# A change to a kernel

A Trainium2 kernel in raw Bass. Each change is traced through the code before it is run; then its result is given, and at the end why.

## The inputs

The reference program's inputs, by name, type and shape:

~~~text
x: float32 [4096, 128]
adj: float32 [4096, 4096]
L0_gnn_kernel: float32 [128, 128]
L0_gnn_bias: float32 [128]
L0_gnn_beta: float32 [4096]
L1_gnn_H_v: float32 [128, 1]
L2_gnn_W: float32 [128, 256]
L2_gnn_b: float32 [128]
L3_gnn_Wq: float32 [128, 128]
L3_gnn_bq: float32 [128]
L3_gnn_Wk: float32 [128, 128]
L3_gnn_bk: float32 [128]
L3_gnn_Wv: float32 [128, 128]
L3_gnn_bv: float32 [128]
L3_gnn_Ws: float32 [128, 128]
L3_gnn_bs: float32 [128]
L3_gnn_Wb: float32 [384, 1]
~~~

## The kernel

This version passes the check below. Parts that the changes do not touch are left out, as marked.

~~~python
from contextlib import ExitStack
import numpy as np
import concourse.bass as bass
from concourse import mybir
F32 = mybir.dt.float32
BF16 = mybir.dt.bfloat16
F16 = mybir.dt.float16
I32 = mybir.dt.int32
ALU = mybir.AluOpType
ACT = mybir.ActivationFunctionType
AX = mybir.AxisListType
P = 128
N = 4096
T = N // P
# ... lines 15 to 18 left out
MQ = T // NQ
SEEN = 2 * (NQ - 1)
H = 4
C = P // H
NC = N // P
QC = 4
QW = QC * P
HALF = QC // 2
# ... lines 27 to 45 stand in the diff
LOW = 0.1 * NEG
SCALE = float(np.float32(1.0) / np.float32(np.sqrt(C)))
def build(nc, x, adj_rows, k0, b0, beta, hv, w2, b2, wq, bq, wkvs, bkvs, wb, out, h1_table, h2_table, kv_table,
          adj_table, mask_table):
    ctx = ExitStack()
    with ctx:
        def sb(name, shape, dt=F32):
            return ctx.enter_context(nc.sbuf_tensor(name, shape, dt))
# ... lines 54 to 60 stand in the diff
        lnw = sb("lnw", [P, 4, T])
        ident = sb("ident", [P, P])
# ... lines 63 to 66 left out
        b0_bc = sb("b0_bc", [P, P])
        b2_bc = sb("b2_bc", [P, P])
# ... lines 69 to 76 stand in the diff
        hT = sb("hT", [P, 2, P])
        aggT = sb("aggT", [P, BW])
        totals = sb("totals", [P, T + 1, 1])
        rden = sb("rden", [P, T, 1])
# ... lines 81 to 87 stand in the diff
        iota_c = iota_s[:, 0:NC, :]
        iota_r = sb("iota_r", [P, T], F16)
# ... lines 90 to 92 left out
        iota_j = sb("iota_j", [P, TB, NP])
        row0 = sb("row0", [P, T])
        seen = sb("seen", [P, 2, TB, T])
        flag = sb("flag", [P, TB, T], BF16)
# ... lines 97 to 102 stand in the diff
        slot = sb("slot", [P, TB, T], F16)
        chunk = sb("chunk", [P, TB, T], F16)
        present = sb("present", [P, TB, NC])
        more = sb("more", [P, TB, NP])
        ends4 = sb("ends4", [P, TB])
        last_end = sb("last_end", [P, 1])
        quads = sb("quads", [P, TB])
# ... lines 110 to 119 stand in the diff
        qdiag = sb("qdiag", [P, 3, P])
        quad_tile = sb("quad_tile", [P, 3 * P], I32)
# ... lines 122 to 124 left out
        adj_flat = sb("adj_flat", [P, FLAT * QC], I32)
        pairs = sb("pairs", [P, 2 * NB + 1], I32)
        ring = work[:, 0:4 * 4096].rearrange("p (q m n) -> p q m n", q=NQ, m=MQ)
        selfterm = work[:, 16384:20480].rearrange("p (t f) -> p t f", t=T)
        degp = work[:, 20480:22528].rearrange("p (q n) -> p q n", q=NQ)
        half_sum = work[:, 16384:18432].rearrange("p (m n) -> p m n", m=MQ // 2)
        quarter_sum = work[:, 18432:19456].rearrange("p (m n) -> p m n", m=MQ // 4)
# ... lines 132 to 138 stand in the diff
        ac = work[:, 0:2048].rearrange("p (b c n) -> p b c n", b=NBUF, c=QC)
        hg1 = work[:, 2048:4112].rearrange("p (b c f) -> p b c f", b=NBUF, c=QC)
        hg2 = work[:, 2048:4096].rearrange("p (b c f) -> p b c f", b=NBUF, c=QC)
        kvg = work[:, 2048:6144].rearrange("p (b c f) -> p b c f", b=NBUF, c=QC)
# ... lines 143 to 146 left out
        eT = work[:, 12800:14848].rearrange("p (c h n) -> p c h n", c=QC, h=H)
        kT = work[:, 14848:15360]
        ring2 = work[:, 4112:4112 + 4 * 4096].rearrange("p (q m n) -> p q m n", q=NQ, m=MQ)
        aggT2 = work[:, 20496:20496 + BW]
# ... lines 151 to 157 stand in the diff
        fin = work[:, 8704:12800].rearrange("p (v t f) -> p v t f", v=4, t=FT)
# ... lines 159 to 166 stand in the diff
        iotas = sem("iotas")
# ... lines 168 to 181 left out
        pads = sem("pads")
# ... lines 183 to 189 stand in the diff
        qv_done = sem("qv_done")
# ... lines 191 to 193 left out
        ac_full = {k: [sem(f"ac_full{k}_{b}") for b in range(NBUF)] for k in (1, 2, 3)}
        hg_full = {k: [sem(f"hg_full{k}_{b}") for b in range(NBUF)] for k in (1, 2, 3)}
        link_a = sem("link_a")
        link_e = {k: sem(f"link_e{k}") for k in (1, 2, 3)}
# ... lines 198 to 218 left out
        s_read = sem("s_read")
# ... lines 220 to 229 stand in the diff
        cst = sem("cst")
# ... lines 231 to 239 left out
        post_done = {k: sem(f"post_done{k}") for k in (1, 2, 3)}
# ... lines 241 to 258 left out
        link_ln = sem("link_ln")
# ... lines 260 to 265 stand in the diff
                return
            eng.wait_ge(s, value)
        def settle(eng):
            eng.nop(nofuse=True)
        def each_tile(eng, body, n=T):
# ... lines 271 to 275 left out
        def overlapped(eng, head, tail, lead=1, n=T):
# ... lines 277 to 289 left out
        def rows_stored(eng, k, t, b):
# ... lines 291 to 306 stand in the diff
                for b in range(NBUF):
                    body(Quad(i, b))
# ... lines 309 to 331 stand in the diff
            return eng.value_load(table[0:1, bass.ds(q, 1)], min_val=0, max_val=most)
        class Link:
            def __init__(self, dve, s, per, turn=0):
                self.dve, self.s, self.per, self.base, self.n = dve, s, per, per * turn, 0
            def __call__(self, ins):
                self.n += 1
                assert self.n <= self.per
                ins.then_inc(self.s, 1)
                self.dve.wait_ge(self.s, self.base + self.n)
                settle(self.dve)
            def end(self):
                assert self.n == self.per, self.n
# ... lines 344 to 347 left out
        def _(sp):
            sp.dma_start(x_sb[:, :, :], x.rearrange("(t p) f -> p t f", p=P)).then_inc(x_full, 16)
# ... lines 350 to 358 left out
            for j, (w, b) in enumerate(zip(wkvs, bkvs)):
                sp.dma_start(wkvs_sb[:, j * P:(j + 1) * P], w).then_inc(ld, 16)
                sp.dma_start(bkvs_bc[:, j * P:(j + 1) * P],
                             b.rearrange("(a f) -> a f", a=1).to_broadcast([P, P])).then_inc(ld, 16)
# ... lines 363 to 378 left out
            def store_rows(k):
# ... lines 380 to 382 left out
                with sp.Fori(0, T // TB) as i:
                    for b in range(TB):
                        sp.wait_ge(ready, TB * i + b + 1)
                        rows = table[0:N, :].rearrange("(p m) f -> p m f", p=P)[:, bass.ds(TB * i + b, 1), :]
                        got = h_sb[:, TB * i + b, :] if k == 2 else row[:, b, :]
                        sp.dma_start(rows.rearrange("p m f -> p (m f)"), got).then_inc(row_stored[b], 16)
            def adj_read(eng, k, q):
                if k == 3:
                    eng.wait_ge(s_read, H * q + 1)
                else:
                    s, n = {1: (lgT_ready, 1), 2: (pv_done[2], 2)}[k]
# ... lines 394 to 399 stand in the diff
                        t = quad_value(sp, quad_tile, q, T)
                        sp.dma_start(mk[:, b, :], mask_table[bass.ds(q * P, P), :]).then_inc(ac_full[k][b], 16)
                        sp.dma_start(qs[:, b, :], qT[:, bass.ds(t * P, P)]).then_inc(ac_full[k][b], 16)
                        return
                    sp.dma_start(ac[:, b, :, :], adj_table[bass.ds(q * P + P, P), :]
                                 .rearrange("p (c n) -> p c n", c=QC)).then_inc(ac_full[k][b], 16)
                def store_mask(g):
                    sp.wait_ge(mk_ready, g.q + 3)
                    settle(sp)
                    sp.dma_start(mask_table[bass.ds(g.q * P, P), :], mk[:, g.b, :]).then_inc(mk_stored[g.b], 16)
                def mask_stored(g):
                    sp.wait_ge(mk_stored[g.b], 16 * (g.turn + 1))
                    settle(sp)
# ... lines 413 to 424 stand in the diff
                    sp.wait_ge(mk_ready, end.q + 3)
                    for n in range(NBUF - 1):
# ... lines 427 to 434 stand in the diff
            last = sp.value_load(pairs[0:1, 2 * NB:2 * NB + 1], min_val=1, max_val=QUADS // 2)
            for n in range(BEHIND):
                sp.dma_start(adj_table[bass.ds(last * (2 * P) + (n + 3) * P, P), :].rearrange("p (c n) -> p c n", c=QC),
                             zeros[:, :].rearrange("p (a n) -> p a n", a=1).to_broadcast([P, QC, P])).then_inc(pads, 16)
# ... lines 439 to 443 left out
            sp.wait_ge(link_e[1], 1)
            for b in range(NBUF - 1):
                sp.wait_ge(hg_full[1][b], 16 * QC * (Quad(0, b).turn + 1))
# ... lines 447 to 451 left out
            sp.wait_ge(post_done[3], T + 1)
# ... lines 453 to 459 stand in the diff
        @block.gpsimd
        def _(pool):
            for s in primed:
                pool.sem_inc(s, 1)
            nc.gpsimd.iota(iota_s[:, :, :], [[1, P], [0, T]], 0, 0, True).then_inc(iotas, 1)
            nc.gpsimd.iota(iota_r[:, :], [[1, T]], -N // 2, T, True).then_inc(iotas, 1)
            nc.gpsimd.iota(iota_n[:, :], [[P, NC]], 0, 1, True).then_inc(iotas, 1)
            nc.gpsimd.iota(iota_j[:, :, :], [[0, TB], [QW, NP]], 0, 0, True).then_inc(iotas, 1)
# ... lines 468 to 477 stand in the diff
            nc.gpsimd.memset(ident[:, :], 0.0).then_inc(cst, 1)
# ... lines 479 to 484 left out
            nc.gpsimd.memset(node_flat[:, :], N).then_inc(padded, 1)
            nc.gpsimd.memset(adj_flat[:, :], ZERO_ROW).then_inc(padded, 1)
            nc.gpsimd.memset(ag[:, :, :, :], 0.0).then_inc(padded, 1)
            pool.wait_ge(padded, 3)
            def store_half(i, h):
                pool.dma_start(adj_table[bass.ds((2 * i + h // 2) * P + P, P), h % 2 * HALF * P:(h % 2 + 1) * HALF * P]
                               .rearrange("p (c n) -> p c n", c=HALF), ag[:, h, :, :]).then_inc(ag_stored[h], 16)
            for h in range(3):
                spare = (QUADS + BEHIND + 3 + h // 2) * P
                pool.dma_start(adj_table[spare:spare + P, h % 2 * HALF * P:(h % 2 + 1) * HALF * P]
                               .rearrange("p (c n) -> p c n", c=HALF), ag[:, h, :, :]).then_inc(ag_stored[h], 16)
            for n in range(2):
# ... lines 497 to 512 stand in the diff
            def gather_pair(i):
# ... lines 514 to 522 left out
            with pool.Fori(0, 2 * NB) as n:
# ... lines 524 to 526 left out
                end = pool.value_load(pairs[0:1, bass.ds(n + 1, 1)], min_val=1, max_val=QUADS // 2)
# ... lines 528 to 533 left out
            for h in range(3):
                pool.wait_ge(ag_stored[h], 16 * last + 32)
                settle(pool)
            pool.wait_ge(ag_stored[3], 16 * last + 32)
            settle(pool)
            pool.sem_inc(ag_all, 1)
# ... lines 540 to 595 stand in the diff
                act.wait_ge(var_ready, k + 1)
                nc.scalar.activation(lnw[:, 3, :], lnw[:, 2, :], ACT.Sqrt).then_inc(std_ready, 1)
                act.wait_ge(ln_ready, k + 1)
                def relu(t, b):
                    if k in (2, 3):
                        wait(act, tr_done, T * (k - 2) + t - 3)
                    if k == 1:
                        wait(act, mean_done, t - 3)
                        rows_stored(act, k, t, b)
                    to = h_sb[:, t, :] if k == 0 else h_t[:, b, 0:P]
                    nc.scalar.activation(to, x_sb[:, t, :], ACT.Relu, bias=nmean[:, bass.ds(t, 1)],
                                         scale=rstd[:, bass.ds(t, 1)]).then_inc(ht_ready[k], 1)
                def features(t, b):
                    act.wait_ge(tr_done, T * (k - 2) + t + 1)
                    wait(act, proj_done, T * (k - 2) + t - 1)
                    nc.scalar.activation(hT[:, b % 2, :], ps[:, b % 2, 0:P], ACT.Copy).then_inc(hT_ready, 1)
# ... lines 612 to 632 left out
            def see(nb, b):
                act.wait_ge(flag_ready, nb + 1)
                for q in range(NQ - 1):
                    act.wait_ge(slot_full[q], 16 * nb + 16)
                    for half in range(2):
                        act.wait_ge(slot_seen, SEEN * nb + 2 * q + half + 1)
                        settle(act)
                        for m in range(MQ // 2 * half, MQ // 2 * (half + 1)):
                            for t in range(TB):
                                ins = nc.scalar.activation(unread[:, m % (MQ // 2) * TB + t, :],
                                                           ring[:, q, m, t * P:(t + 1) * P], ACT.Abs,
                                                           accum_out=seen[:, b, t, q * MQ + m:q * MQ + m + 1])
# ... lines 645 to 647 left out
                for t in range(TB):
                    ins = nc.scalar.activation(hbeta[:, t, :], h_sb[:, nb * TB + t, :], ACT.Copy,
                                               scale=beta_sb[:, bass.ds(nb * TB + t, 1)])
# ... lines 651 to 656 left out
            def exps1(g):
# ... lines 658 to 662 left out
                nc.scalar.activation(e1[:, b % 2, :], ps[:, b % 2, :], ACT.Exp, bias=nbest[:, b:b + 1],
                                     accum_out=part[:, b:b + 1]).then_inc(e_ready[1], 1)
            def mask1(g):
                act.wait_ge(mk_free, g.q + 1)
                nc.scalar.activation(mk[:, g.b, :], ps[:, g.b % 2, :], ACT.Relu, bias=half_neg[:, 0:1],
                                     scale=-1.0).then_inc(mk_ready, 1)
# ... lines 669 to 703 left out
            def exps3(g, heads):
                q, b = g.q, g.b
                act.wait_ge(mx_ready[3], q + 2)
                wait(act, pv_read[3], q)
                for h in heads:
                    nc.scalar.activation(e[:, b % 2, h, :], e[:, b % 2, h, :], ACT.Exp, bias=nbest3[:, b, h:h + 1],
                                         scale=SCALE, accum_out=part3[:, b, h:h + 1]).then_inc(e_ready[3], 1)
            def turned3(g, c):
                act.wait_ge(eT_done[3], QC * g.q + c + 2)
                act.wait_ge(pv_done[3], g.q + 2)
                nc.scalar.activation(eT[:, c, :, :], ps[:, 5, :].rearrange("p (h n) -> p h n", h=H),
                                     ACT.Copy).then_inc(eT_out[3], 1)
            def outputs3(g):
                act.wait_ge(pv_done[3], g.q + 3)
                act.wait_ge(o_done, g.q + 1)
                nc.scalar.activation(outT[:, :], ps[:, 7, 0:P], ACT.Copy).then_inc(oT_out, 1)
# ... lines 720 to 729 left out
            keys(Quad(0, 1))
            exps3(Quad(0, 0), range(H))
            rescale(Quad(0, 0))
            turned3(Quad(0, 0), 0)
# ... lines 734 to 754 stand in the diff
            def row_stats(k, nb):
                for j in range(TB):
                    ins = nc.vector.bn_stats(stats[:, TB * nb + j, :], x_sb[:, TB * nb + j, :])
# ... lines 758 to 777 left out
            def node_terms(k):
                def score(t, b):
                    dve.wait_ge(ht_ready[1], t + 1)
                    wait(dve, post_done[1], t)
                    nc.vector.tensor_tensor_reduce(out=junk, in0=h_t[:, b, 0:P], in1=hv_bc[:, :], scale=1.0,
                                                   scalar=0.0, op0=ALU.mult, op1=ALU.add,
                                                   accum_out=h_t[:, b, P:P + 1]).then_inc(post_done[1], 1)
                def products(t, b):
                    dve.wait_ge(proj_done, T * (k - 2) + t + 1)
                    bank = 2 + b % 2
                    if k == 3:
                        rows_stored(dve, k, t, b)
                    if k == 2:
                        nc.vector.tensor_copy(h_sb[:, t, :], ps[:, bank, P:2 * P])
# ... lines 792 to 798 stand in the diff
                return seen[:, bass.ds(nb % 2, 1), :, :].rearrange("p a t m -> p (a t) m")
# ... lines 800 to 846 left out
            def lists(nb, j):
                n = nb * TB + j
                link = Link(dve, link_l, 1, n)
                begin = dve.value_load(bounds[0:1, bass.ds(n, 1)], min_val=0, max_val=QUADS - NP)
# ... lines 851 to 861 left out
            def number_quads():
# ... lines 863 to 865 left out
                tile, begin = (qval[:, n, :] for n in range(2))
# ... lines 867 to 873 left out
                for n, (v, table) in enumerate(((tile, quad_tile), (first, quad_first))):
                    if n:
                        dve.wait_ge(qv_done, n)
                    for c in range(3):
                        ins = nc.vector.tensor_scalar(qdiag[:, c, :], ident[:, :], v[:, c:c + 1], None, ALU.mult)
                    ins.then_inc(qv_ready, 1)
                    dve.wait_ge(qv_done, n + 1)
# ... lines 881 to 887 stand in the diff
                link.end()
                nc.vector.tensor_copy(stepsi[:, :], steps[:, :]).then_inc(tables_ready, 1)
                dve.wait_ge(tables_ready, 1)
            def reduce_slot(nb, q):
                dve.wait_ge(slot_full[q], 16 * nb + 16 if not isinstance(nb, int) else 16 * (nb + 1))
# ... lines 893 to 941 left out
                row_stats(0, nb)
# ... lines 943 to 949 stand in the diff
            halves = qdiag[:, 0, 0:2 * NC]
            link(nc.vector.tensor_tensor(halves, ident[:, 0:2 * NC], ident[:, 2 * NC:4 * NC], ALU.add))
            nc.vector.tensor_tensor(sel[:, :], halves[:, 0:NC], halves[:, NC:2 * NC], ALU.add)
            link(nc.vector.tensor_scalar(row0[:, :], row0[:, :], 0.5 * N * TB, 1.0 / TB, ALU.add, ALU.mult))
# ... lines 954 to 1037 left out
            nc.vector.tensor_scalar(hmean, ps[:, 6, 0:P], 1.0 / N, None, ALU.mult).then_inc(post_done[1], 1)
            dve.wait_ge(post_done[1], T + 1)
            nc.vector.memset(sm[:, 3:3 + NBUF], 0.0)
            nc.vector.memset(totals[:, :, :], 1.0)
            nc.vector.tensor_copy(acc, hmean.rearrange("p (a f) -> p a f", a=1)
                                  .to_broadcast([P, T + 1, P])).then_inc(state_reset[1], 1)
# ... lines 1044 to 1047 left out
            end = Quad(each_quad(dve, step1), 0)
            dve.wait_ge(e_ready[1], end.q + 3)
# ... lines 1050 to 1053 left out
            node_terms(2)
# ... lines 1055 to 1065 stand in the diff
            def add_block(nb):
                rows = acc[:, TB * nb:TB * nb + TB, :]
# ... lines 1068 to 1076 left out
            dve.wait_ge(dense_read, DB)
            with dve.Fori(0, T // FT) as i:
                link = Link(dve, link_e[2], 1, i)
                tiles = bass.ds(FT * i, FT)
# ... lines 1081 to 1086 left out
            dve.wait_ge(stat_done2, T // FT + 1)
# ... lines 1088 to 1092 left out
            def scores(g):
# ... lines 1094 to 1098 left out
                for h in range(H):
                    dve.wait_ge(s_done, H * q + h + 2)
                    settle(dve)
                    nc.vector.tensor_tensor_reduce(out=e[:, b % 2, h, :], in0=ps[:, 1 + h, :], in1=mk[:, b, :], scale=1.0,
                                                   scalar=capped3[:, b, h:h + 1], op0=ALU.subtract, op1=ALU.max,
                                                   accum_out=best3[:, b, h:h + 1]).then_inc(s_read, 1)
            def maxima3(g):
# ... lines 1106 to 1109 left out
                nc.vector.tensor_scalar(nbest3[:, b, :], best3[:, b, :], -SCALE, None, ALU.mult).then_inc(mx_ready[3], 1)
                nc.vector.tensor_scalar(capped3[:, (b + 1) % NBUF, :], best3[:, b, :], cap[:, bass.ds(q + 1, 1)], None,
                                        ALU.min).then_inc(cap_ready, 1)
            def turned3(g, c):
                dve.wait_ge(eT_done[3], QC * g.q + c + 2)
# ... lines 1115 to 1134 left out
            def finish3():
                link = Link(dve, link_e[3], FIN_LINKS)
                def out_of(i):
                    return fin[:, i, :, :]
                def zeds(i):
# ... lines 1140 to 1168 stand in the diff
                scores(g.ahead(2))
# ... lines 1170 to 1184 stand in the diff
            turned3(Quad(0, 0), 1)
            end = Quad(each_quad(dve, step3), 0)
            dve.wait_ge(e_ready[3], H * end.q + H + 3)
            settle(dve)
            finish3()
        @block.tensor
# ... lines 1191 to 1197 stand in the diff
                    pe.wait_ge(ht_ready[1], t + 1)
                    mm(ps[:, 6, 0:P], ones[:, :], h_t[:, b, 0:P], start=isinstance(t, int) and t == 0,
                       stop=False).then_inc(mean_done, 1)
                def turn(t, b):
                    pe.wait_ge(ht_ready[k], t + 1)
                    wait(pe, hT_ready, T * (k - 2) + t - 1)
                    nc.tensor.transpose(ps[:, b % 2, 0:P], h_t[:, b, 0:P], ident[:, :]).then_inc(tr_done, 1)
                def multiply(t, b):
                    pe.wait_ge(hT_ready, T * (k - 2) + t + 1)
                    wait(pe, post_done[k], t - 1)
                    rows, bank = hT[:, b % 2, :], 2 + b % 2
                    if k == 2:
# ... lines 1210 to 1216 stand in the diff
                    each_tile(pe, add_rows)
                else:
                    overlapped(pe, turn, multiply)
            def places(nb):
# ... lines 1221 to 1224 left out
                mm(ps[:, 5, 256:384], ones_b[:, :], flags, start=True, stop=True).then_inc(place_done, 1)
# ... lines 1226 to 1234 left out
            def fold(nb, j):
                pe.wait_ge(list_out, nb * TB + j + 1)
                mm(ps[:, 7 if j % 2 else 3, P:P + NC], quarters[:, j % 2, :], sel[:, :], start=True, stop=True).then_inc(fold_done, 1)
# ... lines 1238 to 1360 left out
            def scores(g):
# ... lines 1362 to 1365 left out
                for h in range(H):
                    rows = slice(C * h, C * h + C)
# ... lines 1368 to 1430 left out
~~~

## The check

Each version is built for the chip and then run in the instruction-level simulator with its race detector on. The run must end, and the outputs must be finite and agree with the reference within bounds. A version can fail by a data race, a semaphore race, a deadlock, NaN or inf, wrong values, a read of memory that it has not written, or a refusal by the build. The simulator fills memory that was never written with NaN and refuses most reads of bytes that still belong to an earlier tile. The race detector takes semaphore waits and drains, with what follows from them, as order. Queue order serves between TensorE's matmuls and transposes, except in the row-tile case below; on another engine it does not order a compute instruction's write after an earlier compute instruction's read, whatever the distance. It also counts as data races, when nothing orders them, two engines on one PSUM bank and 32-partition quadrant, reads included; two matmuls from different row tiles of one tiling mode into one bank and quadrant; and two Pool instructions in which different Q7 cores both read or both write the same 16 partitions, the cores being counted from each operand's start partition. A wait on an engine's compute instruction covers its earlier compute instructions. Most reads of SBUF or PSUM bytes last written under another tensor's name are refused, padding included.

## Change 1, to the kernel above

~~~diff
--- before.py
+++ after.py
@@ -27,19 +27,20 @@
 NP = N // QW
 QUADS = T * NP
 NBUF = 4
+NBUF2 = 4
 STEPS = -(-QUADS // NBUF)
 BEHIND = 2 * (NBUF - 1)
 FLAT = QUADS + 2 * NBUF
 ZERO_ROW = NB * P * T * TB
 DB = 3
 DT = DB * TB
-FIXED = (T - DT) // NBUF - 1
+FIXED = (T - DT) // NBUF2 - 1
 EARLY = 2 * MQ
-EACH = (DB * T - EARLY) // (FIXED * NBUF)
-MOST2 = (T - DT) * NP // NBUF
+EACH = (DB * T - EARLY) // (FIXED * NBUF2)
+MOST2 = (T - DT) * NP // NBUF2
 FT = 8
 GROUPS = T // FT
-FIN_LINKS = 1 + 7 * GROUPS
+FIN_LINKS = 1 + 4 * GROUPS
 EPS = 1e-5
 NEG = -1e30
 HIGH = 1e30
@@ -54,7 +55,8 @@
         def sem(name):
             return ctx.enter_context(nc.semaphore(name))
         x_sb = sb("x_sb", [P, T, P])
-        h_sb = sb("h_sb", [P, T, P])
+        h_wide = sb("h_wide", [P, T, P + 1])
+        h_sb = h_wide[:, :, 0:P]
         stats = sb("stats", [P, T, 6])
         rstd = sb("rstd", [P, T])
         nmean = sb("nmean", [P, T])
@@ -69,8 +71,8 @@
         beta_sb = sb("beta_sb", [P, T])
         wq_sb = sb("wq_sb", [P, P])
         bq_sb = sb("bq_sb", [P, 1])
-        wkvs_sb = sb("wkvs_sb", [P, 3 * P])
-        bkvs_bc = sb("bkvs_bc", [P, 3 * P])
+        wkvs_sb = sb("wkvs_sb", [P, 3 * P + 1])
+        bkvs_bc = sb("bkvs_bc", [P, 3 * P + 1])
         wb_bc = sb("wb_bc", [P, 3 * P])
         hv_bc = sb("hv_bc", [P, P])
         h_t = sb("h_t", [P, TB, P + 1])
@@ -81,7 +83,7 @@
         unread = sb("unread", [P, MQ // 2 * TB, P], BF16)
         tiny = sb("tiny", [P, 1])
         half_neg = sb("half_neg", [P, 1])
-        work = sb("work", [P, 31240])
+        work = sb("work", [P, 30592])
         tri = sb("tri", [P, P], BF16)
         ones_b = sb("ones_b", [P, P], BF16)
         iota_s = sb("iota_s", [P, P, T], F16)
@@ -97,6 +99,7 @@
         pos = sb("pos", [P, TB, T])
         run = sb("run", [P, TB, T])
         stage = sb("stage", [P, NBUF, QC], I32)
+        adj_stage = sb("adj_stage", [P, 2, QC], I32)
         node_flat = sb("node_flat", [P, FLAT * QC], I32)
         posi = sb("posi", [P, TB, T], I32)
         sloti = sb("sloti", [P, TB, T], I32)
@@ -110,10 +113,11 @@
         ends = sb("ends", [P, T + 1])
         bounds = sb("bounds", [P, T + 1], I32)
         step_at = sb("step_at", [P, STEPS])
+        step_at2 = sb("step_at2", [P, MOST2])
         steps = sb("steps", [P, 2])
         stepsi = sb("stepsi", [P, 2], I32)
         sparse = sb("sparse", [P, 1])
-        below = sb("below", [P, STEPS])
+        below = sb("below", [P, MOST2])
         qnum = sb("qnum", [P, 3])
         qcmp = sb("qcmp", [P, 3, T])
         qval = sb("qval", [P, 3, 3])
@@ -132,7 +136,7 @@
         hbeta = work[:, 19456:19968].rearrange("p (t f) -> p t f", t=TB)
         upd = work[:, 22528:23040].rearrange("p (t f) -> p t f", t=TB)
         inv = work[:, 23040:23044]
-        ag = work[:, 30216:31240].rearrange("p (h c n) -> p h c n", h=4, c=HALF)
+        ag = work[:, 29568:30592].rearrange("p (h c n) -> p h c n", h=4, c=HALF)
         onehot = work[:, 23048:27144].bitcast(F16).rearrange("p (b s m) -> p b s m", b=2, s=P)
         coded = work[:, 27144:29192].bitcast(F16).rearrange("p (b v c m) -> p b v c m", b=2, v=2, c=NC)
         quarters = work[:, 29192:29448].rearrange("p (b s) -> p b s", b=2)
@@ -151,7 +155,8 @@
         outT, hmean, sm = (work[:, 15360 + P * n:15360 + P * n + P] for n in range(3))
         qs = work[:, 16384:16896].rearrange("p (b n) -> p b n", b=NBUF)
         mk = work[:, 16896:17920].bitcast(BF16).rearrange("p (b n) -> p b n", b=NBUF)
-        junk = work[:, 24704:24832]
+        junks = work[:, 24704:24960].rearrange("p (n f) -> p n f", n=2)
+        junk = junks[:, 0, :]
         kvrow = work[:, 6656:7680].rearrange("p (b f) -> p b f", b=TB)
         acc = work[:, 25344:29568].rearrange("p (t f) -> p t f", t=T + 1)
         acc3 = work[:, 25344:29700].rearrange("p (t h c) -> p t h c", t=T + 1, h=H)
@@ -159,8 +164,8 @@
         qT = work[:, 20480:24704]
         xr = h_sb
         rden3 = work[:, 29700:29700 + H * T].rearrange("p (t h) -> p t h", h=H)
-        zed3, xz = (work[:, 29956 + T * n:29956 + T * (n + 1)] for n in range(2))
-        xw = work[:, 18432:20480].rearrange("p (b t f) -> p b t f", b=2, t=FT)
+        zed3 = work[:, 29956:29956 + T]
+        xz = h_wide[:, :, P:P + 1]
         prodw = work[:, 6656:7680].rearrange("p (t f) -> p t f", t=FT)
         ps = ctx.enter_context(nc.psum_tensor("ps", [P, 8, 512], F32))
         ld = sem("ld")
@@ -183,7 +188,9 @@
         ag_all = sem("ag_all")
         padded = sem("padded")
         bounds_ready = sem("bounds_ready")
-        staged = {k: sem(f"staged{k}") for k in range(4)}
+        adj_staged = sem("adj_staged")
+        first_staged = sem("first_staged")
+        staged2 = sem("staged2")
         ag_full = [sem(f"ag_full{h}") for h in range(4)]
         ag_stored = [sem(f"ag_stored{h}") for h in range(4)]
         qv_ready = sem("qv_ready")
@@ -220,10 +227,9 @@
         oT_out = sem("oT_out")
         o_done = sem("o_done")
         wb_ready = sem("wb_ready")
-        xw_ready = sem("xw_ready")
-        xz_ready = sem("xz_ready")
-        xs_ready = sem("xs_ready")
-        dif_ready = sem("dif_ready")
+        gate_ready = sem("gate_ready")
+        scaled = sem("scaled")
+        fin_ready = sem("fin_ready")
         z_ready = sem("z_ready")
         ez_ready = sem("ez_ready")
         fin_out = sem("fin_out")
@@ -260,6 +266,8 @@
         link_up = sem("link_up")
         link_m = sem("link_m")
         link_u = sem("link_u")
+        link_w = sem("link_w")
+        xs_ready = sem("xs_ready")
         NLD = 15
         def wait(eng, s, value):
             if isinstance(value, int) and value <= 0:
@@ -291,16 +299,12 @@
             wait(eng, row_stored[b], 4 * T * (k - 1) + 4 * (t - b))
         def wide_row(v):
             return v.rearrange("p (a f) -> p a f", a=1).to_broadcast([P, FT, P])
-        def turned_out(i):
-            return 2 if i == 0 else 7 * i - 2
-        def blended(i):
-            return 11 + 7 * i if i < GROUPS - 1 else FIN_LINKS
         class Quad:
-            def __init__(self, turn, b):
-                self.turn, self.b, self.q = turn + b // NBUF, b % NBUF, NBUF * turn + b
+            def __init__(self, turn, b, bufs=NBUF):
+                self.turn, self.b, self.q, self.bufs = turn + b // bufs, b % bufs, bufs * turn + b, bufs
             def ahead(self, n):
-                turn = self.turn + (self.b + n) // NBUF if (self.b + n) // NBUF else self.turn
-                return Quad(turn, (self.b + n) % NBUF)
+                turn = self.turn + (self.b + n) // self.bufs if (self.b + n) // self.bufs else self.turn
+                return Quad(turn, (self.b + n) % self.bufs, self.bufs)
         def each_quad(eng, body):
             last = eng.value_load(stepsi[0:1, 0:1], min_val=1, max_val=STEPS)
             with eng.Fori(0, last) as i:
@@ -309,23 +313,26 @@
             return last
         def sparse_quads(eng, body, beside=None, between=None):
             for turn in range(FIXED):
-                for b in range(NBUF):
-                    body(Quad(turn, b))
+                for b in range(NBUF2):
+                    body(Quad(turn, b, NBUF2))
                     if beside:
-                        beside(turn * NBUF + b)
+                        beside(turn * NBUF2 + b)
             if between:
                 between()
             last = eng.value_load(stepsi[0:1, 1:2], min_val=FIXED + 1, max_val=MOST2)
             with eng.Fori(FIXED, last) as i:
-                for b in range(NBUF):
-                    body(Quad(i, b))
+                for b in range(NBUF2):
+                    body(Quad(i, b, NBUF2))
             return last
         def first_sparse(eng):
             return eng.value_load(bounds[0:1, DT:DT + 1], min_val=DT, max_val=DT * NP)
         def quad_of_unit(u):
             return -(-(u + 1 - EARLY) // EACH) - 1
+        BUFS = {1: NBUF, 2: NBUF2, 3: NBUF}
         def adj_loaded(eng, k, g):
-            eng.wait_ge(ac_full[k][g.b], (32 if k == 3 else 16) * (g.turn + 1))
+            parts = {1: 2, 2: 1, 3: 3}[k]
+            copied = 16 if k != 2 and g.b < NBUF - 1 else 0
+            eng.wait_ge(ac_full[k][g.b], 16 * parts * (g.turn + 1) - copied)
         def nodes_gathered(eng, k, g):
             eng.wait_ge(hg_full[k][g.b], 16 * QC * (g.turn + 1))
         def quad_value(eng, table, q, most):
@@ -394,6 +401,9 @@
                     eng.wait_ge(s, q + n)
             def load_adj(k):
                 begin = first_sparse(sp) if k == 2 else 0
+                bufs = BUFS[k]
+                def load_index(g):
+                    sp.dma_start(stage[:, g.b, :], node_flat[:, bass.ds(QC * g.q, QC)]).then_inc(ac_full[k][g.b], 16)
                 def load(g):
                     q, b = g.q + begin, g.b
                     if k == 3:
@@ -413,12 +423,14 @@
                     sp.sem_inc(mk_free, 1)
                 def step(g):
                     adj_read(sp, k, g.q)
-                    load(g.ahead(NBUF - 1))
+                    if k != 2:
+                        load_index(g.ahead(bufs - 1))
+                    load(g.ahead(bufs - 1))
                     if k == 1:
                         store_mask(g)
                         mask_stored(g)
-                for b in range(NBUF - 1):
-                    load(Quad(0, b))
+                for b in range(bufs - 1):
+                    load(Quad(0, b, bufs))
                 steps = sparse_quads(sp, step) if k == 2 else each_quad(sp, step)
                 if k == 1:
                     end = Quad(steps, 0)
@@ -427,8 +439,8 @@
                         sp.dma_start(mask_table[bass.ds((end.q + n) * P, P), :], mk[:, 0, :]).then_inc(mk_all, 16)
                     sp.wait_ge(mk_all, 16 * (NBUF - 1))
                     settle(sp)
-                for b in range(NBUF - 1):
-                    adj_loaded(sp, k, Quad(steps, b))
+                for b in range(bufs - 1):
+                    adj_loaded(sp, k, Quad(steps, b, bufs))
                     settle(sp)
             sp.wait_ge(list_read, T + 2)
             settle(sp)
@@ -453,7 +465,7 @@
             sp.wait_ge(q_out, T)
             load_adj(3)
             for i in range(GROUPS):
-                sp.wait_ge(link_e[3], blended(i))
+                sp.wait_ge(fin_ready, i + 1)
                 sp.dma_start(out[FT * P * i:FT * P * (i + 1), :].rearrange("(t p) f -> p t f", p=P),
                              x_sb[:, FT * i:FT * i + FT, :]).then_inc(fin_out, 16)
             sp.wait_ge(fin_out, 16 * GROUPS)
@@ -468,10 +480,11 @@
             nc.gpsimd.iota(row0[:, :], [[P * T * TB, NB], [1, TB]], -ZERO_ROW, 0, True).then_inc(iotas, 1)
             nc.gpsimd.iota(qnum[:, :], [[P, 3]], 0, 1, True).then_inc(iotas, 1)
             nc.gpsimd.iota(step_at[:, :], [[NBUF, STEPS]], 0, 0, True).then_inc(iotas, 1)
+            nc.gpsimd.iota(step_at2[:, :], [[NBUF2, MOST2]], 0, 0, True).then_inc(iotas, 1)
             nc.gpsimd.memset(ones_b[:, :], 1.0).then_inc(iotas, 1)
             nc.gpsimd.memset(tri[:, :], 1.0).then_inc(iotas, 1)
             nc.gpsimd.memset(gate[:, :, :], 1.0).then_inc(iotas, 1)
-            pool.wait_ge(iotas, 10)
+            pool.wait_ge(iotas, 11)
             nc.gpsimd.memset(gate[:, :, 0:1], 0.0).then_inc(iotas, 1)
             nc.gpsimd.affine_select(out=tri[:, :], in_=tri[:, :], compare_op=ALU.is_gt, fill=0.0,
                                     base=0, pattern=[[1, P]], channel_multiplier=-1).then_inc(iotas, 1)
@@ -497,16 +510,16 @@
                 pool.dma_start(adj_table[(QUADS + BEHIND + 2) * P:(QUADS + BEHIND + 3) * P, n * HALF * P:(n + 1) * HALF * P]
                                .rearrange("p (c n) -> p c n", c=HALF), ag[:, 3, :, :]).then_inc(ag_full[3], 16)
             def place_quad(i, n):
-                nc.gpsimd.tensor_copy(stage[:, n, :], adj_flat[:, bass.ds(2 * QC * i + QC * n, QC)]).then_inc(staged[0], 1)
+                nc.gpsimd.tensor_copy(adj_stage[:, n, :], adj_flat[:, bass.ds(2 * QC * i + QC * n, QC)]).then_inc(adj_staged, 1)
             def gather_half(i, h):
-                pool.wait_ge(staged[0], 2 * i + h // 2 + 1)
+                pool.wait_ge(adj_staged, 2 * i + h // 2 + 1)
                 pool.wait_ge(ag_stored[h], 16 * i + 16)
                 settle(pool)
                 for c in range(HALF):
                     at = h % 2 * HALF + c
                     nc.gpsimd.indirect_dma_start(
                         out=ag[:, h, c, :], out_offset=None, in_=adj_rows,
-                        in_offset=bass.IndirectOffsetOnAxis(ap=stage[:, h // 2, at:at + 1], axis=0)).then_inc(ag_full[h], 16)
+                        in_offset=bass.IndirectOffsetOnAxis(ap=adj_stage[:, h // 2, at:at + 1], axis=0)).then_inc(ag_full[h], 16)
             def half_gathered(i, h):
                 pool.wait_ge(ag_full[h], 32 * i + 32)
                 settle(pool)
@@ -540,56 +553,46 @@
             def gather_nodes(k):
                 rows, table = {1: (hg1, h1_table), 2: (hg2, h2_table), 3: (kvg, kv_table)}[k]
                 begin = first_sparse(pool) if k == 2 else 0
+                bufs = BUFS[k]
+                firsts = {1: NBUF - 1, 2: NBUF2, 3: NBUF - 1}
                 def place_index(g):
-                    nc.gpsimd.tensor_copy(stage[:, g.b, :], node_flat[:, bass.ds(QC * (g.q + begin), QC)]).then_inc(staged[k], 1)
+                    nc.gpsimd.tensor_copy(stage[:, g.b, :], node_flat[:, bass.ds(QC * (g.q + begin), QC)]).then_inc(first_staged, 1)
                 def gather(g):
-                    q, b = g.q, g.b
-                    pool.wait_ge(staged[k], q + 1)
+                    b = g.b
+                    if isinstance(g.q, int) and g.q < firsts[k]:
+                        pool.wait_ge(first_staged, sum(firsts[n] for n in range(1, k)) + b + 1)
+                    elif k == 2:
+                        pool.wait_ge(staged2, g.q - firsts[2] + 1)
+                    else:
+                        adj_loaded(pool, k, g)
                     settle(pool)
                     for c in range(QC):
                         nc.gpsimd.indirect_dma_start(
                             out=rows[:, b, c, :], out_offset=None, in_=table,
                             in_offset=bass.IndirectOffsetOnAxis(ap=stage[:, b, c:c + 1], axis=0)).then_inc(hg_full[k][b], 16)
                 def step(g):
-                    nodes_gathered(pool, k, g)
-                    settle(pool)
-                    place_index(g.ahead(NBUF))
                     pool.wait_ge(pv_done[k], g.q + 2)
-                    settle(pool)
-                    gather(g.ahead(NBUF - 1))
-                for b in range(NBUF):
-                    place_index(Quad(0, b))
+                    gather(g.ahead(bufs - 1))
+                for b in range(firsts[k]):
+                    place_index(Quad(0, b, bufs))
                 pool.wait_ge(tables_ready, 1)
                 for b in range(TB):
                     pool.wait_ge(row_stored[b], 4 * T * k)
-                for b in range(NBUF - 1):
-                    gather(Quad(0, b))
+                for b in range(bufs - 1):
+                    gather(Quad(0, b, bufs))
                 steps = sparse_quads(pool, step) if k == 2 else each_quad(pool, step)
-                for b in range(NBUF - 1):
-                    nodes_gathered(pool, k, Quad(steps, b))
+                for b in range(bufs - 1):
+                    nodes_gathered(pool, k, Quad(steps, b, bufs))
                     settle(pool)
-                pool.wait_ge(staged[k], Quad(steps, NBUF).q)
-                settle(pool)
+                if k == 2:
+                    pool.wait_ge(staged2, bufs * steps)
+                    settle(pool)
             pool.wait_ge(pads, 16 * (5 + BEHIND))
             gather_nodes(1)
             gather_nodes(2)
             pool.wait_ge(link_e[2], T // FT)
             nc.gpsimd.memset(acc3, 0.0).then_inc(state_reset[3], 1)
             gather_nodes(3)
-            pool.wait_ge(wb_ready, 1)
-            pool.wait_ge(post_done[3], T)
-            for i in range(GROUPS):
-                rows = xr[:, FT * i:FT * i + FT, :]
-                wait(pool, xz_ready, i - 1)
-                nc.gpsimd.tensor_tensor(xw[:, i % 2, :, :], rows, wide_row(wb_bc[:, P:2 * P]), ALU.mult).then_inc(xw_ready, 1)
-            for i in range(GROUPS):
-                rows = slice(FT * i, FT * i + FT)
-                nc.gpsimd.tensor_tensor(x_sb[:, rows, :], x_sb[:, rows, :], xr[:, rows, :], ALU.add).then_inc(xs_ready, 1)
-            pool.wait_ge(xs_ready, GROUPS)
-            for i in range(GROUPS):
-                rows = slice(FT * i, FT * i + FT)
-                pool.wait_ge(link_e[3], turned_out(i))
-                nc.gpsimd.tensor_tensor(xr[:, rows, :], fin[:, i, :, :], xr[:, rows, :], ALU.subtract).then_inc(dif_ready, 1)
         @block.scalar
         def _(act):
             def normalise(k):
@@ -734,21 +737,20 @@
             keys(Quad(0, 2))
             exps3(Quad(0, 1), (0,))
             each_quad(act, step3)
-            def row_sums(i):
-                act.wait_ge(xw_ready, i + 1)
-                for j in range(FT):
-                    ins = nc.scalar.activation(xw[:, i % 2, j, :], xw[:, i % 2, j, :], ACT.Copy,
-                                               accum_out=xz[:, FT * i + j:FT * i + j + 1])
-                ins.then_inc(xz_ready, 1)
             def exps_of(i):
                 zeds = zed3[:, FT * i:FT * i + FT]
                 act.wait_ge(z_ready, i + 1)
                 nc.scalar.activation(zeds, zeds, ACT.Exp).then_inc(ez_ready, 1)
-            row_sums(0)
-            for i in range(1, GROUPS):
-                row_sums(i)
-                exps_of(i - 1)
-            exps_of(GROUPS - 1)
+            def scale(i):
+                act.wait_ge(gate_ready, i + 1)
+                for j in range(FT):
+                    ins = nc.scalar.activation(fin[:, i, j, :], fin[:, i, j, :], ACT.Copy,
+                                               scale=zed3[:, FT * i + j:FT * i + j + 1])
+                ins.then_inc(scaled, 1)
+            for i in range(GROUPS):
+                exps_of(i)
+                if i < GROUPS - 1:
+                    scale(i)
         @block.vector
         def _(dve):
             dve.wait_ge(x_full, 16)
@@ -792,7 +794,8 @@
                         ins = nc.vector.tensor_tensor(acc[:, t, :], ps[:, bank, 0:P], b2_bc[:, :], ALU.add)
                     else:
                         nc.vector.tensor_tensor(kvrow[:, b, :], ps[:, bank, 0:2 * P], bkvs_bc[:, 0:2 * P], ALU.add)
-                        ins = nc.vector.tensor_tensor(xr[:, t, :], ps[:, bank, 2 * P:3 * P], bkvs_bc[:, 2 * P:3 * P], ALU.add)
+                        ins = nc.vector.tensor_tensor(h_wide[:, t, :], ps[:, bank, 2 * P:3 * P + 1],
+                                                      bkvs_bc[:, 2 * P:3 * P + 1], ALU.add)
                     ins.then_inc(post_done[k], 1)
                 each_tile(dve, score if k == 1 else products)
             def seen_of(nb):
@@ -881,7 +884,7 @@
                     link(nc.vector.tensor_copy(table[:, :], ps[:, 1, 0:3 * P]))
                 link(nc.vector.tensor_scalar(cap[:, :], quad_first[:, :], LOW - HIGH, HIGH, ALU.mult, ALU.add))
                 link(nc.vector.tensor_tensor(sparse[:, :], ends[:, T:T + 1], ends[:, DT:DT + 1], ALU.subtract))
-                nc.vector.tensor_scalar(below[:, :], step_at[:, :], sparse[:, 0:1], None, ALU.is_lt)
+                nc.vector.tensor_scalar(below[:, :], step_at2[:, :], sparse[:, 0:1], None, ALU.is_lt)
                 link(nc.vector.tensor_scalar(step_at[:, :], step_at[:, :], ends[:, T:T + 1], None, ALU.is_lt))
                 nc.vector.tensor_reduce(steps[:, 0:1], step_at[:, :], AX.X, ALU.add)
                 link(nc.vector.tensor_reduce(steps[:, 1:2], below[:, :], AX.X, ALU.add))
@@ -943,7 +946,7 @@
             moments(0, NB)
             dve.wait_ge(ld, 16 * NLD)
             dve.wait_ge(cst, 5)
-            dve.wait_ge(iotas, 12)
+            dve.wait_ge(iotas, 13)
             dve.wait_ge(ht_ready[0], T)
             dve.wait_ge(padded, 3)
             link = Link(dve, link_s, 2)
@@ -1055,11 +1058,24 @@
             def step2(g):
                 q, b = g.q, g.b
                 t = quad_value(dve, quad_tile, q + begin2, T)
+                ahead = g.ahead(NBUF2)
+                nodes_gathered(dve, 2, g)
+                settle(dve)
+                nc.vector.tensor_copy(stage[:, b, :], node_flat[:, bass.ds(QC * (ahead.q + begin2), QC)]).then_inc(staged2, 1)
                 dve.wait_ge(pv_done[2], q + 3)
                 settle(dve)
                 nc.vector.tensor_tensor(acc[:, t, :], acc[:, t, :], ps[:, b, 0:P], ALU.add).then_inc(pv_read[2], 1)
                 dve.wait_ge(pv_read[2], q + 3)
                 settle(dve)
+            link = Link(dve, link_w, 1)
+            nc.vector.tensor_tensor(wb_bc[:, 0:P], wb_bc[:, 0:P], wb_bc[:, 2 * P:3 * P], ALU.add)
+            link(nc.vector.tensor_tensor(wb_bc[:, P:2 * P], wb_bc[:, P:2 * P], wb_bc[:, 2 * P:3 * P], ALU.subtract))
+            link.end()
+            for n, rows in enumerate((wkvs_sb, bkvs_bc)):
+                ins = nc.vector.tensor_tensor_reduce(out=junks[:, n, :], in0=rows[:, 2 * P:3 * P], in1=wb_bc[:, P:2 * P], scale=1.0,
+                                                     scalar=0.0, op0=ALU.mult, op1=ALU.add,
+                                                     accum_out=rows[:, 3 * P:3 * P + 1])
+            ins.then_inc(wb_ready, 1)
             nc.vector.memset(acc[:, T:T + 1, :], 0.0).then_inc(state_reset[2], 1)
             dve.wait_ge(state_reset[2], 2)
             begin2 = first_sparse(dve)
@@ -1140,29 +1156,40 @@
                     return zed3[:, FT * i:FT * i + FT]
                 def outputs(i):
                     tiles = slice(FT * i, FT * i + FT)
+                    sums = zeds(i).rearrange("p (t a) -> p t a", a=1)
                     link(nc.vector.tensor_tensor(out_of(i).rearrange("p t (c h) -> p t h c", h=H),
                                                  acc3[:, tiles, :, 0:C],
                                                  rden3[:, tiles, :].rearrange("p t (h a) -> p t h a", a=1)
                                                  .to_broadcast([P, FT, H, C]), ALU.mult))
                     link(nc.vector.tensor_tensor(prodw, out_of(i), wide_row(wb_bc[:, 0:P]), ALU.mult))
+                    if i:
+                        gate_of(i - 1)
                     link(nc.vector.tensor_reduce(zeds(i), prodw, AX.X, ALU.add))
-                    dve.wait_ge(xz_ready, i + 1)
-                    nc.vector.tensor_tensor(zeds(i), zeds(i), xz[:, FT * i:FT * i + FT], ALU.add).then_inc(z_ready, 1)
+                    nc.vector.tensor_tensor(sums, sums, xz[:, tiles, :], ALU.add).then_inc(z_ready, 1)
+                    nc.vector.tensor_tensor(out_of(i), out_of(i), xr[:, tiles, :], ALU.subtract)
+                def gate_of(i):
+                    dve.wait_ge(ez_ready, i + 1)
+                    link(nc.vector.tensor_scalar(zeds(i), zeds(i), 1.0, None, ALU.add))
+                    nc.vector.reciprocal(zeds(i), zeds(i)).then_inc(gate_ready, 1)
                 def blend(i):
                     tiles = slice(FT * i, FT * i + FT)
-                    dve.wait_ge(ez_ready, i + 1)
-                    link(nc.vector.tensor_scalar(zeds(i), zeds(i), 1.0, None, ALU.add))
-                    link(nc.vector.reciprocal(zeds(i), zeds(i)))
-                    dve.wait_ge(dif_ready, i + 1)
-                    link(nc.vector.tensor_tensor(out_of(i), xr[:, tiles, :], zeds(i).rearrange("p (t a) -> p t a", a=1)
-                                                 .to_broadcast([P, FT, P]), ALU.mult))
-                    link(nc.vector.tensor_tensor(x_sb[:, tiles, :], out_of(i), x_sb[:, tiles, :], ALU.add))
+                    dve.wait_ge(scaled, i + 1)
+                    nc.vector.tensor_tensor(x_sb[:, tiles, :], out_of(i), x_sb[:, tiles, :], ALU.add).then_inc(fin_ready, 1)
+                def blend_tiles(i):
+                    dve.wait_ge(gate_ready, i + 1)
+                    for j in range(FT):
+                        t = FT * i + j
+                        ins = nc.vector.scalar_tensor_tensor(x_sb[:, t, :], fin[:, i, j, :], zed3[:, t:t + 1], x_sb[:, t, :],
+                                                             ALU.mult, ALU.add)
+                    ins.then_inc(fin_ready, 1)
                 link(nc.vector.reciprocal(rden3, acc3[:, 0:T, :, C:C + 1].rearrange("p t h a -> p t (h a)")))
+                dve.wait_ge(xs_ready, GROUPS)
                 outputs(0)
                 for i in range(1, GROUPS):
                     outputs(i)
                     blend(i - 1)
-                blend(GROUPS - 1)
+                gate_of(GROUPS - 1)
+                blend_tiles(GROUPS - 1)
                 link.end()
             def step3(g):
                 turned3(g, 3)
@@ -1170,15 +1197,16 @@
                 maxima3(g.ahead(2))
                 turned3(g.ahead(1), 1)
                 add_up3(g)
-            nc.vector.tensor_tensor(wb_bc[:, 0:P], wb_bc[:, 0:P], wb_bc[:, 2 * P:3 * P], ALU.add)
-            nc.vector.tensor_tensor(wb_bc[:, P:2 * P], wb_bc[:, P:2 * P], wb_bc[:, 2 * P:3 * P],
-                                    ALU.subtract).then_inc(wb_ready, 1)
             nc.vector.memset(sm[:, NBUF * H:2 * NBUF * H], 0.0)
             dve.wait_ge(state_reset[3], 2)
             nc.vector.memset(acc3[:, :, :, C:C + 1], 1.0).then_inc(state_reset[3], 1)
             dve.wait_ge(state_reset[3], 3)
             nc.vector.tensor_scalar(capped3[:, 0, :], best3[:, NBUF - 1, :], cap[:, 0:1], None, ALU.min).then_inc(cap_ready, 1)
             nc.vector.memset(qT[:, T * P:(T + 1) * P], 0.0).then_inc(post_done[3], 1)
+            dve.wait_ge(post_done[3], T)
+            for i in range(GROUPS):
+                tiles = slice(FT * i, FT * i + FT)
+                nc.vector.tensor_tensor(x_sb[:, tiles, :], x_sb[:, tiles, :], xr[:, tiles, :], ALU.add).then_inc(xs_ready, 1)
             for b in range(2):
                 scores(Quad(0, b))
                 maxima3(Quad(0, b))
@@ -1191,7 +1219,7 @@
         def _(pe):
             mm = nc.tensor.matmul
             pe.wait_ge(cst, 5)
-            pe.wait_ge(iotas, 12)
+            pe.wait_ge(iotas, 13)
             pe.wait_ge(ld, 16 * NLD)
             def project(k):
                 def add_rows(t, b):
@@ -1210,7 +1238,8 @@
                         ins = mm(ps[:, bank, 0:2 * P], rows, w2_sb[:, :, :].rearrange("p a o -> p (a o)"), start=True, stop=True)
                     else:
                         wait(pe, q_out, t - 1)
-                        mm(ps[:, bank, 0:3 * P], rows, wkvs_sb[:, :], start=True, stop=True)
+                        pe.wait_ge(wb_ready, 1)
+                        mm(ps[:, bank, 0:3 * P + 1], rows, wkvs_sb[:, :], start=True, stop=True)
                         ins = mm(ps[:, bank + 2, 0:P], wq_sb[:, :], rows, start=True, stop=True)
                     ins.then_inc(proj_done, 1)
                 if k == 1:
~~~

### Trace

1. The hunks, in order.
 - Constants: `NBUF2 = 4`. FIXED, EACH and MOST2 use it. `FIN_LINKS = 1 + 4 * GROUPS`.
 - `h_wide` [P, T, 129], with `h_sb` as its view. `wkvs_sb` and `bkvs_bc` gain column 384. `work` is 30592 wide and `ag` sits at 29568:30592. `adj_stage`, `step_at2`, `below` [P, MOST2] and `junks` appear or change.
 - `xz` is column 128 of `h_wide`, and `xw` goes.
 - Semaphores: `adj_staged`, `first_staged`, `staged2`, `gate_ready`, `scaled`, `fin_ready`, `link_w`. `xs_ready` moves.
 - `Quad` takes `bufs`, and `adj_loaded` counts index DMAs.
 - SP loads indices in k=1 and 3. Output waits use `fin_ready`.
 - Pool: one more iota, `adj_stage`, a new `gather_nodes`, and no final block.
 - ACT: `scale` replaces `row_sums`.
 - DVE: the stage copy in `step2`, weight folding, x_sb plus xr, a new finish.
 - PE: a 385-column matmul waiting on `wb_ready`.

2. Constants. T=32, NP=8, QUADS=256, DT=12. FIXED = 20//4-1 = 4 and MOST2 = 20*8/4 = 40, as before. Space: h_wide adds 128 bytes, the two weight columns 8, adj_stage 32 and step_at2 160. `work` drops 2592 and `below` drops 96. The total shrinks.

3. Does `ag` at 29568 collide? `acc` ends at 25344+33*128 = 29568, so it touches without overlap. `quarters` ends at 29448. `acc3` (to 29700), `rden3` and `zed3` (to 29988) do overlap `ag`. The Pool engine waits for all `ag_stored` counts before `ag_all`, and only later issues `memset(acc3, 0.0)`. rden3 and zed3 are written later still, in finish3. Closed on printed views; lines 143 to 146 are left out.

4. Iotas. Eleven increments now precede `pool.wait_ge(iotas, 11)`; two more make 13, which DVE and PE await. `step_at2` is read after that. Sparse is at least 20, so the count is at least 5, matching min_val FIXED+1.

5. `ac_full` in k=1. Slot 0, turn 0 gets only the adjacency load: 16, and the wait is 32-16. Turn 1 adds index and adjacency: 48, and the wait is 64-16. Slot 3, turn 0 gets 32 with no subtraction. At the end, slots 0 to 2 hold 16(S+1)+16S = 32(S+1)-16. In k=3 mask, qs and index give 48(S+1)-16. All agree, and each wait asks for every outstanding DMA on that semaphore. As the Trainium skill's DMA page says, only the full count means landed data.

6. Can SP overwrite stage while a gather reads it? At step q it writes slot (q-1)%4 after `adj_read`: `lgT_ready` at q+1 in k=1, `s_read` at H*q+1 in k=3. The latter reaches quad q-1's scores, which need its gathered keys, if the left-out prime is 1. In k=1 SP has also passed `store_mask` of quad q-1, whose mask comes from logits; that logits use the gathered score is likely, but its lines are left out. The same chain puts the Pool wait on `ac_full` before that semaphore's next increments.

7. Pool counts. `firsts` gives 3, 4, 3. The waits are 1..3, then 4..7, then 8..10, in increment order. In k=2, quad 3 is an int below 4 and waits 7. Quad 4 waits `staged2` 1, raised in DVE step 0, which copies index 4. Middle: quad 10 waits 7, raised in step 6 with `ahead` 10. Last: 4S increments, and Pool waits `bufs * steps`. The largest index quad is 96+39*4+3+4 = 259, below 264. Values up to 4096 survive the Vector engine's fp32.

8. Does DVE overwrite stage or race on `hg_full[2]`? It first runs `nodes_gathered(dve, 2, g)`, so that slot's gather is over. The next gather there needs the DVE copy's `staged2`. Both are ordered. A cycle? Pool step q needs pv of quad q-1 and DVE copy q-1; that copy needs gather q-1 and DVE step q-2, both earlier. The 16 fixed steps publish enough for gathers through 19 before `between`. No cycle is visible.

9. Transition from k=1 to k=2. Pool no longer calls `nodes_gathered` in each step, and the tail waits only slots 0 to 2. `place_index(Quad(0, 3, bufs))` then writes slot 3, whose last gather was quad 4S-1. Is that gather ordered before? Pool's last step waits `pv_done[1]` at 4S+1, naming quad 4S-2 with two primes. The logits run ahead: DVE's `e_ready[1], end.q+3` implies exps of one quad past the end. If PE takes logits of 4S-1 before pv of 4S-2, its wait on gathered scores closes this; that order stands in left-out PE lines. It stays the thinnest place.

10. From k=2 to k=3. Slot 3 was last copied by DVE in step 4S-1, after its gather. SP writes it after `q_out` T, behind all of project(3). Pool's slots 0 to 2 follow `staged2` and the gathered waits.

11. Weight folding. The `ld` wait precedes it. `link_w` has one link, which `end` confirms. The reduces read the linked wb_bc[:, P:2P] and write column 384 of both tensors. PE waits `wb_ready` before reading 0:385. 385 fp32 fit one 512-column bank. DVE adds 129 columns into `h_wide[:, t, :]`, so xz is W·w plus b·w, the old row sum. `junks` ends at 24960, below acc at 25344.

12. x_sb += xr. DVE waits its own post_done[3] at T. ACT's relu reads of x_sb precede via ht_ready, PE and proj_done. finish3 waits xs_ready at 4.

13. Finish. Links: 1, then three per `outputs` and one per `gate_of`, so 17 = FIN_LINKS. Group 0: z_ready 1, subtraction issued, ACT exp gives ez_ready 1. outputs(1) calls gate_of(0), raising gate_ready 1. That wait on an engine's instruction covers the earlier subtraction, so ACT `scale(0)` reads finished fin. blend(0) waits scaled 1. The middle trips repeat. Last: gate_of(3), and `blend_tiles` waits gate_ready 4, with ACT skipping scale(3). fin_ready reaches 4. prodw is rewritten only after the linked reduce.

14. Value: x + xr + (out-xr)/(1+exp(z)), as before. `scalar_tensor_tensor` has SBUF operands with a [P,1] scalar, which is legal. h_sb as a view serves every printed slice; flattening in left-out lines is not seen.

15. Weighing. No printed line gives a certain fault. The riskiest new access is Pool's write of stage slot 3 at the start of k=2; the closing line is `pool.wait_ge(pv_done[k], g.q + 2)` through the pipeline's lookahead. Were that short, a data race would come first. The forecast is a pass.

Verdict before the run: it passes the check (chance of passing: 75 in 100).

### Result

The version passed the check. It also gave the right result on a Trainium2 chip.

## Why change 1 passed

A near version failed with a semaphore race:

~~~text
SemaphoreRace: DVE (I-5033) increments semaphore 122:staged2 from 4 to 5 and is not ordered after Pool (I-1747)'s wait for it >= 2, which can be met by Pool (I-1700) (incremented it to 2) and also by this update: on hardware the wait may pass after either.
~~~

From that version to this one:

~~~diff
--- before.py
+++ after.py
@@ -555,15 +555,15 @@
                 begin = first_sparse(pool) if k == 2 else 0
                 bufs = BUFS[k]
+                firsts = {1: NBUF - 1, 2: NBUF2, 3: NBUF - 1}
                 def place_index(g):
-                    nc.gpsimd.tensor_copy(stage[:, g.b, :], node_flat[:, bass.ds(QC * (g.q + begin), QC)]).then_inc(
-                        staged2 if k == 2 else first_staged, 1)
-                def gather(g, loaded=True):
+                    nc.gpsimd.tensor_copy(stage[:, g.b, :], node_flat[:, bass.ds(QC * (g.q + begin), QC)]).then_inc(first_staged, 1)
+                def gather(g):
                     b = g.b
-                    if k == 2:
-                        pool.wait_ge(staged2, g.q + 1)
-                    elif loaded:
+                    if isinstance(g.q, int) and g.q < firsts[k]:
+                        pool.wait_ge(first_staged, sum(firsts[n] for n in range(1, k)) + b + 1)
+                    elif k == 2:
+                        pool.wait_ge(staged2, g.q - firsts[2] + 1)
+                    else:
                         adj_loaded(pool, k, g)
-                    else:
-                        pool.wait_ge(first_staged, (bufs - 1) * (k // 2) + b + 1)
                     settle(pool)
                     for c in range(QC):
@@ -574,5 +574,5 @@
                     pool.wait_ge(pv_done[k], g.q + 2)
                     gather(g.ahead(bufs - 1))
-                for b in range(bufs if k == 2 else bufs - 1):
+                for b in range(firsts[k]):
                     place_index(Quad(0, b, bufs))
                 pool.wait_ge(tables_ready, 1)
@@ -580,5 +580,5 @@
                     pool.wait_ge(row_stored[b], 4 * T * k)
                 for b in range(bufs - 1):
-                    gather(Quad(0, b, bufs), False)
+                    gather(Quad(0, b, bufs))
                 steps = sparse_quads(pool, step) if k == 2 else each_quad(pool, step)
                 for b in range(bufs - 1):
@@ -586,5 +586,5 @@
                     settle(pool)
                 if k == 2:
-                    pool.wait_ge(staged2, bufs * steps + bufs)
+                    pool.wait_ge(staged2, bufs * steps)
                     settle(pool)
             pool.wait_ge(pads, 16 * (5 + BEHIND))
~~~

The easiest place to break was the handover in `gather_nodes(2)`. Pool places the indices of quads 0 to 3, and DVE's `step2` places all later ones.

In the near version both raised `staged2`: Pool four times, to 4, and DVE from 4 to 5 and on. DVE's `step2` for quad 0 is ordered by `nodes_gathered(dve, 2, g)` after the gather of quad 0, and so after Pool's wait for 1. Nothing orders it after Pool's wait for 2 before the gather of quad 1, nor after the increments which that wait counted. The message names that wait, and the increments by Pool to 2 and by DVE to 5 that can both meet it.

Here `place_index` raises only `first_staged`. Quads 0 to 3 wait for 4 to 7 on it, since k=1 left it at 3. `staged2` belongs to DVE alone: quad 4 waits for 1, and `g.q - firsts[2] + 1` shifts the rest. The final wait drops the same four, to `bufs * steps`. Every wait is then met by one engine's increments in sequence.

The deciding rule is the one behind the message: where another engine's later increment could also meet a wait, that increment must be ordered after the wait or after the increments that the wait counted.

The trace in hindsight. Step 7 decided it: its waits 1..3, 4..7 and 8..10, quad 4 at `staged2` 1, quad 10 at 7, the end at 4S and the largest index quad 259 below 264 all recount correctly. It assigns `first_staged` to Pool and `staged2` to DVE, but never asks whether two engines raise one semaphore, the fault of the near version.

Step 6 (the primes, the logits' use of the gathered score) and step 9 (the `pv_done` primes, PE's order of logits and pv) rested on left-out lines, as did step 14 on uses of `h_sb`. The passing run settles these for the checker. The chip result was right as well. Step 9 ranked slot 3 as riskiest; the printed failure points to the index handover instead.

To carry over. When a change moves part of a staging job to another engine, list which engine raises each semaphore, and check that any later increment by the other engine that could also meet a wait is ordered after that wait or after the increments that it counted. Where the semaphores are split, recount the offsets of the waits and the final wait.
